# A change to a kernel

A Trainium2 kernel in Tile for eight cores. Each change is traced through the code before it is run; then its result is given, and at the end why.

## The inputs

From the reference program:

~~~python
kernel_name = 'mk_macaron_d1_jaxref_r2_359466'
~~~

The reference program's inputs, by name, type and shape, before any split over the cores:

~~~text
L0_attn_x: bfloat16 [8, 2048, 512]
L0_attn_Wa: bfloat16 [512, 512]
L0_attn_Wx: bfloat16 [512, 512]
L0_attn_ba: bfloat16 [512]
L0_attn_bx: bfloat16 [512]
L0_attn_Lam: bfloat16 [512]
L0_ffn_Wq: bfloat16 [512, 512]
L0_ffn_routers: bfloat16 [255, 512]
L0_ffn_leaf_keys: bfloat16 [256, 512]
L0_ffn_leaf_values: bfloat16 [256, 512]
L0_ffn_Wout_w: bfloat16 [512, 512]
L0_ffn_Wout_b: bfloat16 [512]
~~~

## The kernel

This version passes the check below.

~~~python
import math
import ml_dtypes
import numpy as np
import concourse.bass as bass
import concourse.tile as tile
from concourse import mybir
from concourse.libnrt import (
    PhysicalAddress,
    get_dma_mask_from_physical,
    logical_to_physical_core_id,
)
dt = mybir.dt
A = mybir.AluOpType
F = mybir.ActivationFunctionType
BF, FH, F32, I32 = dt.bfloat16, dt.float16, dt.float32, dt.int32
T = 2048
D = 512
EPS = 1e-5
LN8 = math.log(8.0)
CHUNKS = [256, 512, 512, 512, 256]
LAT = 0.2
def input_shard_spec():
    return {"L0_attn_x": (("core_a", "core_b", "hbm"), None, None)}
def _bitrev(v, bits):
    r = 0
    for _ in range(bits):
        r = (r << 1) | (v & 1)
        v >>= 1
    return r
def _tables():
    pa = np.zeros((128, 128), np.float32)
    pb = np.zeros((128, 128), np.float32)
    for l in range(7):
        for p in range(2**l):
            pa[2**l - 1 + _bitrev(p, l), 2**l + p] = 1.0
    for p in range(128):
        pb[_bitrev(p, 7), p] = 1.0
    p8 = np.zeros((256, 256), np.float32)
    s = 2.0**-9
    for p in range(128):
        left, right = _bitrev(p, 8), _bitrev(p + 128, 8)
        p8[left, p] = s
        p8[right, p] = s
        p8[right, 128 + p] = s
        p8[left, 128 + p] = -s
    ident = np.eye(128, dtype=np.float32)
    tab = np.concatenate([ident, pa, pb, p8[:128], p8[128:]], axis=1)
    return tab.astype(ml_dtypes.bfloat16)
class Buf:
    def __init__(self, pool, tag, shape, dtype, cap, tile_=None):
        self.pool, self.tag, self.shape, self.dtype, self.cap = pool, tag, shape, dtype, cap
        self.t = tile_
        self.users = 0
        self.placed = tile_ is not None
    def __getitem__(self, ix):
        if self.t is None:
            self.t = self.pool.tile(list(self.shape), self.dtype, name=self.tag, tag=self.tag, bufs=self.cap)
        return self.t[ix]
class Plan:
    def __init__(self):
        self.ops = []
        self.w, self.r = {}, {}
    def op(self, engs, fn, r=(), w=(), table=None, bias=0.0):
        o = dict(i=len(self.ops), engs=engs, fn=fn, table=table, bias=bias, deps=set(), succ=[])
        def norm(items):
            return [(it, None) if isinstance(it, Buf) else it for it in items]
        def over(d, b, part):
            m = d.get(id(b), {})
            return [e for p, e in m.items() if part is None or p is None or p == part]
        r, w = norm(r), norm(w)
        for b, p in r:
            for e in over(self.w, b, p):
                o["deps"].update(e)
        for b, p in w:
            for e in over(self.w, b, p) + over(self.r, b, p):
                o["deps"].update(e)
        for b, p in r:
            self.r.setdefault(id(b), {}).setdefault(p, set()).add(o["i"])
        for b, p in w:
            if p is None:
                self.r[id(b)] = {}
                self.w[id(b)] = {None: {o["i"]}}
            else:
                self.r.get(id(b), {}).pop(p, None)
                self.w.setdefault(id(b), {})[p] = {o["i"]}
        o["deps"].discard(o["i"])
        o["bufs"] = list({id(b): b for b, _ in r + w}.values())
        for b in o["bufs"]:
            b.users += 1
        self.ops.append(o)
        return o
    def schedule(self):
        ops = self.ops
        for o in ops:
            for d in o["deps"]:
                ops[d]["succ"].append(o["i"])
        for o in reversed(ops):
            c = min(o["engs"].values())
            o["prio"] = c + LAT + max([ops[j]["prio"] for j in o["succ"]], default=0.0)
        for o in ops:
            o["key"] = -(o["prio"] + o["bias"])
        nd = {o["i"]: len(o["deps"]) for o in ops}
        ready_at = {o["i"]: 0.0 for o in ops}
        cand = {o["i"] for o in ops if nd[o["i"]] == 0}
        engines = {e for o in ops for e in o["engs"]}
        free = {e: 0.0 for e in engines}
        used, freed_at = {}, {}
        left = {}
        table = "gen"
        order = []
        t = 0.0
        pending = []
        def backlog(a, o):
            return sum(
                ops[j]["engs"][a]
                for j in cand
                if j != o["i"] and a in ops[j]["engs"] and ready_at[j] <= t + 0.5 and (len(ops[j]["engs"]) == 1 or ops[j]["key"] < o["key"])
            )
        while cand:
            pending.sort(key=lambda z: z[0])
            while pending and pending[0][0] <= t + 1e-9:
                _, tag = pending.pop(0)
                used[tag] -= 1
            did = False
            for e in sorted(engines, key=lambda z: free[z]):
                if free[e] > t + 1e-9:
                    continue
                best = None
                for i in sorted(cand, key=lambda j: (ops[j]["key"], j)):
                    o = ops[i]
                    if e not in o["engs"] or ready_at[i] > t + 1e-9:
                        continue
                    need = {}
                    for b in o["bufs"]:
                        if not b.placed:
                            need[(b.tag, b.cap)] = need.get((b.tag, b.cap), 0) + 1
                    if any(used.get(tg, 0) + n > cap for (tg, cap), n in need.items()):
                        continue
                    c = o["engs"][e]
                    if any(max(free[a], t) + backlog(a, o) + ca + 0.3 < t + c for a, ca in o["engs"].items() if a != e):
                        continue
                    best = o
                    break
                if best is None:
                    continue
                o = best
                did = True
                c = o["engs"][e]
                if e == "A" and o["table"] and o["table"] != table:
                    c += 1.3
                    table = o["table"]
                for b in o["bufs"]:
                    if not b.placed:
                        b.placed = True
                        used[b.tag] = used.get(b.tag, 0) + 1
                        left[id(b)] = b.users
                end = t + c
                free[e] = end
                order.append((o, e, t, end))
                cand.discard(o["i"])
                for b in o["bufs"]:
                    if id(b) in left:
                        left[id(b)] -= 1
                        if left[id(b)] == 0:
                            pending.append((max(end, freed_at.get(id(b), 0)) + LAT, b.tag))
                        freed_at[id(b)] = max(end, freed_at.get(id(b), 0))
                for j in o["succ"]:
                    nd[j] -= 1
                    ready_at[j] = max(ready_at[j], end + LAT)
                    if nd[j] == 0:
                        cand.add(j)
            if not did:
                nxt = [ready_at[i] for i in cand if ready_at[i] > t + 1e-9]
                nxt += [f for f in free.values() if f > t + 1e-9] + [p[0] for p in pending if p[0] > t + 1e-9]
                if not nxt:
                    raise RuntimeError(f"plan stuck at {t}: {[(ops[i]['engs'], [b.tag for b in ops[i]['bufs']]) for i in cand]}")
                t = min(nxt)
        assert len(order) == len(ops)
        self.span = max(z[3] for z in order)
        return order
def kernel(tc, ins, outs):
    nc = tc.nc
    eng = {"V": nc.vector, "A": nc.scalar, "P": nc.gpsimd, "T": nc.tensor, "S": nc.sync}
    PE, S = nc.tensor, nc.scalar
    x = ins["L0_attn_x"]
    out = outs[0]
    table = nc.inline_tensor(_tables(), name="own_tables")
    nch = len(CHUNKS)
    starts = [sum(CHUNKS[:k]) for k in range(nch)]
    recv = nc.dram_tensor("own_recv", [7, T, D], BF)
    pl = Plan()
    op = pl.op
    def v2(n):
        return 0.07 + n * 0.00053
    def v4(n):
        return 0.07 + n * 0.00027
    def v1(n):
        return 0.07 + n * 0.00105
    def ap(n):
        return (n + 61) / 1200.0 + 0.02
    def asb(n):
        return (n + 112) / 1200.0 + 0.02
    def pt2(n):
        return 0.1 + n * 0.002
    def pts(n):
        return 0.2 + n * 0.00083
    def mm_(n, cnt=1):
        return cnt * max(0.027, n / 2000.0)
    with (
        tc.sbuf_pool(name="const", bufs=1) as cp,
        tc.sbuf_pool(name="work", bufs=1) as wp,
        tc.psum_pool(name="ps", bufs=1) as pp,
    ):
        def const(name, shape, d):
            return Buf(cp, name, shape, d, 1, cp.tile(list(shape), d, name=name))
        tab = const("tab", [128, 896], BF)
        identh = const("identh", [128, 128], FH)
        GT = const("GT", [128, 4, 256], BF)
        GTc = const("GTc", [128, 4, 256], BF)
        Wa = const("Wa", [128, 4, D], BF)
        Wx = const("Wx", [128, 4, D], BF)
        M = const("M", [128, 2, D], BF)
        Mc = const("Mc", [128, 2, D], BF)
        rm = const("rm", [128, 2], FH)
        onesd = const("onesd", [128, 1], BF)
        brow = const("brow", [1, D], BF)
        krow = const("krow", [1, 128], BF)
        vec = const("vec", [128, 3, 4], BF)
        hba = const("hba", [128, 4], F32)
        hbx = const("hbx", [128, 4], F32)
        cexp = const("cexp", [128, 4], F32)
        quarter = const("quarter", [128, 1], F32)
        ident = tab[:, 0:128]
        def big(tag, cap, d=BF):
            return Buf(wp, tag, [128, 4, 512], d, cap)
        def sm(tag, n, cap, d=F32):
            return Buf(wp, tag, [128, n], d, cap)
        def ps(d=F32, n=512):
            return Buf(pp, "ps", [128, n], d, 8)
        xs = []
        for k in range(nch):
            xs.append(Buf(wp, "x%d" % k, None, BF, 1, wp.tile([128, CHUNKS[k] // 128, 512], BF, name="x%d" % k)))
        Wq = Buf(wp, "tr", None, BF, 3, wp.tile([128, 4, 512], BF, name="Wq"))
        rt = Buf(wp, "ti", None, BF, 3, wp.tile([128, 4, 512], BF, name="rt"))
        Wo = Buf(wp, "at", None, BF, 3, wp.tile([128, 4, 512], BF, name="Wo"))
        def ld(q, done, buf, part, dst, src):
            eng[q].dma_start(out=dst, in_=src)
            op({"D%d" % len(pl.ops): done}, lambda e: None, w=[(buf, part) if part is not None else buf])
        def ldx(q, done, k):
            C, s0 = CHUNKS[k], starts[k]
            ld(q, done, xs[k], None, xs[k][:, :, :], x[0, s0 : s0 + C, :].rearrange("(j p) d -> p j d", p=128))
        ld("S", 2.5, rt, "r0", rt[0:127, 0, :], ins["L0_ffn_routers"][0:127, :])
        ld("A", 2.5, tab, None, tab[:, :], table[:, :])
        ld("S", 3.0, rt, "r1", rt[:, 1, :], ins["L0_ffn_routers"][127:255, :])
        ldx("A", 3.5, 0)
        ld("S", 5.0, Wq, None, Wq[:, :, :], ins["L0_ffn_Wq"].rearrange("(b p) d -> p b d", p=128))
        ld("A", 6.0, rt, "lv", rt[:, 2:4, :], ins["L0_ffn_leaf_values"].rearrange("(b p) d -> p b d", p=128))
        ld("S", 7.0, Wo, None, Wo[:, :, :], ins["L0_ffn_Wout_w"].rearrange("(b p) d -> p b d", p=128))
        with nc.allow_non_contiguous_dma("small vectors"):
            for i, nm in enumerate(("L0_attn_ba", "L0_attn_bx", "L0_attn_Lam")):
                ld("P", 9.0, vec, i, vec[:, i, :], ins[nm].rearrange("(b p) -> p b", p=128))
        ld("P", 9.0, brow, None, brow[:, :], ins["L0_ffn_Wout_b"].rearrange("(o d) -> o d", o=1))
        ldx("S", 9.0, 1)
        ld("A", 10.0, Wa, None, Wa[:, :, :], ins["L0_attn_Wa"].rearrange("(b p) d -> p b d", p=128))
        ld("A", 11.5, Wx, None, Wx[:, :, :], ins["L0_attn_Wx"].rearrange("(b p) d -> p b d", p=128))
        for k in range(2, nch):
            ldx("S", 11.5 + 1.5 * (k - 1), k)
        op({"V": 0.3}, lambda e: (e.memset(krow[:, :], 2.0**-8), e.memset(onesd[:, :], 1.0 / D), e.memset(quarter[:, :], 0.25)), w=[krow, onesd, quarter])
        def copy(e, dst, src):
            if e is S:
                e.copy(dst, src)
            else:
                e.tensor_copy(dst, src)
        op({"V": 0.11}, lambda e: e.tensor_copy(identh[:, :], ident), r=[tab], w=[identh])
        wmv = sm("wmv", 8, 1)
        wst = sm("wst", 24, 1)
        wnb = Buf(wp, "wnb", [128, 4], BF, 1)
        rT = Buf(wp, "t", [128, 4, 256], BF, 3)
        for b in range(4):
            p_ = ps()
            def f(e, b=b, p_=p_):
                e.matmul(p_[:, 0:128], lhsT=rt[0:127, 0, b * 128 : (b + 1) * 128], rhs=tab[0:127, 128:256], start=True, stop=True)
                e.matmul(p_[:, 128:256], lhsT=rt[:, 1, b * 128 : (b + 1) * 128], rhs=tab[:, 256:384], start=True, stop=True)
            op({"T": mm_(128, 4)}, f, r=[(rt, "r0"), (rt, "r1"), tab], w=[p_], bias=50)
            op({"A": ap(256), "V": v1(256)}, lambda e, b=b, p_=p_: copy(e, rT[:, b, :], p_[:, 0:256]), r=[p_], w=[(rT, b)], bias=50)
        for b in range(4):
            def f(e, b=b):
                e.bn_stats(wst[:, b * 6 : b * 6 + 6], Wq[:, b, :])
                e.bn_aggr(wmv[:, 2 * b : 2 * b + 2], wst[:, b * 6 : b * 6 + 6])
            op({"V": 0.7}, f, r=[Wq], w=[(wst, b), (wmv, b)])
        op({"V": 0.07}, lambda e: e.tensor_scalar(wnb[:, :], wmv[:, 0:8].rearrange("p (b t) -> p b t", t=2)[:, :, 0], -1.0, None, A.mult), r=[wmv], w=[wnb])
        for b in range(4):
            p_ = ps()
            def f(e, b=b, p_=p_):
                for q in range(4):
                    e.matmul(p_[:, 0:256], lhsT=Wq[:, q, b * 128 : (b + 1) * 128], rhs=rT[:, q, :], start=(q == 0), stop=(q == 3))
            op({"T": mm_(256, 6)}, f, r=[Wq, rT], w=[p_], bias=50)
            op({"A": ap(256), "V": v1(256)}, lambda e, b=b, p_=p_: copy(e, GT[:, b, :], p_[:, 0:256]), r=[p_], w=[(GT, b)], bias=50)
        for b in range(4):
            p_ = ps()
            def f(e, b=b, p_=p_):
                for q in range(4):
                    e.matmul(p_[:, 0:256], lhsT=Wq[:, q, b * 128 : (b + 1) * 128], rhs=rT[:, q, :], start=(q == 0), stop=False)
                for q in range(4):
                    e.matmul(p_[:, 0:256], lhsT=wnb[:, q : q + 1].broadcast_to([128, 128]), rhs=rT[:, q, :], start=False, stop=(q == 3))
            op({"T": mm_(256, 8)}, f, r=[Wq, rT, wnb], w=[p_])
            op({"A": ap(256), "V": v1(256)}, lambda e, b=b, p_=p_: copy(e, GTc[:, b, :], p_[:, 0:256]), r=[p_], w=[(GTc, b)])
        op({"V": 0.1}, lambda e: e.memset(GTc[:, :, 0:1], 1.0 / D), w=[GTc])
        lvT = Buf(wp, "t", [128, 4, 256], BF, 3)
        for b in range(4):
            p_ = ps()
            def f(e, b=b, p_=p_):
                for h in range(2):
                    e.matmul(p_[:, 0:256], lhsT=rt[:, 2 + h, b * 128 : (b + 1) * 128], rhs=tab[:, 384 + h * 256 : 640 + h * 256], start=(h == 0), stop=(h == 1))
            op({"T": mm_(256, 3)}, f, r=[(rt, "lv"), tab], w=[p_])
            op({"A": ap(256), "V": v1(256)}, lambda e, b=b, p_=p_: copy(e, lvT[:, b, :], p_[:, 0:256]), r=[p_], w=[(lvT, b)])
        WoT = big("s", 3)
        for h in range(2):
            p_ = ps(BF, 1024)
            def f(e, h=h, p_=p_):
                for bb in range(2):
                    for o in range(4):
                        b = 2 * h + bb
                        e.transpose(p_[:, bb * 512 + o * 128 : bb * 512 + (o + 1) * 128], Wo[:, o, b * 128 : (b + 1) * 128], ident)
            op({"T": mm_(128, 8)}, f, r=[Wo, tab], w=[p_])
            op({"V": 0.6, "A": ap(1024)}, lambda e, h=h, p_=p_: copy(e, WoT[:, 2 * h : 2 * h + 2, :], p_[:, :].rearrange("p (b c) -> p b c", b=2)), r=[p_], w=[(WoT, h)])
        mst = sm("mst", 12, 1)
        mmv = sm("mmv", 4, 1)
        for h in range(2):
            p_ = ps()
            def f(e, h=h, p_=p_):
                for b in range(4):
                    e.matmul(p_[:, :], lhsT=lvT[:, b, h * 128 : (h + 1) * 128], rhs=WoT[:, b, :], start=(b == 0), stop=(b == 3 and h == 1))
                if h == 0:
                    e.matmul(p_[:, :], lhsT=krow[:, :], rhs=brow[:, :], start=False, stop=True)
            op({"T": mm_(512, 5)}, f, r=[lvT, WoT, krow, brow], w=[p_])
            def g(e, h=h, p_=p_):
                e.bn_stats(mst[:, 6 * h : 6 * h + 6], p_[:, :])
                e.bn_aggr(mmv[:, 2 * h : 2 * h + 2], mst[:, 6 * h : 6 * h + 6])
            op({"V": 0.75}, g, r=[p_], w=[(mst, h), (mmv, h)])
            op({"A": ap(512)}, lambda e, h=h, p_=p_: e.copy(M[:, h, :], p_[:, :]), r=[p_], w=[(M, h)])
            op({"V": 0.65}, lambda e, h=h, p_=p_: e.tensor_scalar(Mc[:, h, :], p_[:, :], mmv[:, 2 * h : 2 * h + 1], None, A.subtract), r=[p_, (mmv, h)], w=[(Mc, h)])
        op({"V": 0.07}, lambda e: e.tensor_copy(rm[:, :], mmv[:, 0:4].rearrange("p (b t) -> p b t", t=2)[:, :, 0]), r=[mmv], w=[rm])
        l1, l2 = sm("l1", 4, 1), sm("l2", 4, 1)
        def f(e):
            e.tensor_scalar(hba[:, :], vec[:, 0, :], 0.5, None, A.mult)
            e.tensor_scalar(hbx[:, :], vec[:, 1, :], 0.5, None, A.mult)
            e.tensor_scalar(l2[:, :], vec[:, 2, :], 0.0, -0.5 * LN8, A.min, A.add)
        op({"V": 0.21}, f, r=[vec], w=[hba, hbx, l2])
        def f(e):
            e.activation(l1[:, :], vec[:, 2, :], F.Abs)
            e.activation(l1[:, :], l1[:, :], F.Exp, scale=-1.0)
            e.activation(l1[:, :], l1[:, :], F.Ln, bias=1.0)
        op({"A": 3.5}, f, r=[vec], w=[l1], bias=-20)
        op({"V": 0.07}, lambda e: e.tensor_tensor(cexp[:, :], l2[:, :], l1[:, :], A.subtract), r=[l1, l2], w=[cexp])
        def rsqrt(v, n, tag):
            h = sm(tag + "h", 4, 2, I32)
            y = sm(tag + "y", 4, 2)
            a = sm(tag + "a", 4, 2)
            c = {"V": 0.08}
            op(c, lambda e: e.tensor_scalar(h[:, :n], v[:, :n].bitcast(I32), 1, None, A.logical_shift_right), r=[v], w=[h])
            op(c, lambda e: e.tensor_scalar(y[:, :n].bitcast(I32), h[:, :n], -1.0, float(0x5F3759DF), A.mult, A.add), r=[h], w=[y])
            for _ in range(2):
                op(c, lambda e: e.scalar_tensor_tensor(a[:, :n], y[:, :n], -0.5, y[:, :n], A.mult, A.mult), r=[y], w=[a])
                op(c, lambda e: e.tensor_tensor(a[:, :n], a[:, :n], v[:, :n], A.mult), r=[a, v], w=[a])
                op(c, lambda e: e.scalar_tensor_tensor(y[:, :n], a[:, :n], 1.5, y[:, :n], A.add, A.mult), r=[a, y], w=[y])
            return y
        def stage_ln1(k):
            nj = CHUNKS[k] // 128
            xt = xs[k]
            st = sm("bst", 24, 2)
            mv = sm("mv", 8, nch)
            nm = sm("nm", 4, 2)
            for j in range(nj):
                def f(e, j=j):
                    e.bn_stats(st[:, 6 * j : 6 * j + 6], xt[:, j, :])
                    e.bn_aggr(mv[:, 2 * j : 2 * j + 2], st[:, 6 * j : 6 * j + 6])
                    e.tensor_scalar(nm[:, j : j + 1], mv[:, 2 * j : 2 * j + 1], -1.0, None, A.mult)
                op({"V": 0.77}, f, r=[(xt, j)], w=[(st, j), (mv, j), (nm, j)])
                def g(e, j=j):
                    if e is S:
                        e.activation(xt[:, j, :], xt[:, j, :], F.Identity, bias=nm[:, j : j + 1])
                    else:
                        e.tensor_scalar(xt[:, j, :], xt[:, j, :], mv[:, 2 * j : 2 * j + 1], None, A.subtract)
                op({"V": 0.26, "A": asb(512) + 0.09}, g, r=[(mv, j), (nm, j), (xt, j)], w=[(xt, j)])
            v = sm("v1", 4, 2)
            op({"V": 0.08}, lambda e: e.tensor_scalar(v[:, :nj], mv[:, : 2 * nj].rearrange("p (b t) -> p b t", t=2)[:, :, 1], 1.0, EPS, A.mult, A.add), r=[mv], w=[v])
            y = rsqrt(v, nj, "r1")
            hr = sm("hr1", 4, 3)
            op({"V": 0.08}, lambda e: e.tensor_scalar(hr[:, :nj], y[:, :nj], 0.5, None, A.mult), r=[y], w=[hr])
            xcT = big("xcT", 3)
            for h in range((nj + 1) // 2):
                w = min(2, nj - h * 2)
                p_ = ps(BF, 1024)
                def f(e, h=h, w=w, p_=p_):
                    for jj in range(w):
                        for b in range(4):
                            e.transpose(p_[:, b * 256 + jj * 128 : b * 256 + (jj + 1) * 128], xt[:, 2 * h + jj, b * 128 : (b + 1) * 128], ident)
                op({"T": mm_(128, 4 * w)}, f, r=[(xt, 2 * h + jj) for jj in range(w)] + [tab], w=[p_])
                def g(e, h=h, w=w, p_=p_):
                    copy(e, xcT[:, :, h * 256 : h * 256 + w * 128], p_[:, :].rearrange("p (b c) -> p b c", b=4)[:, :, : w * 128])
                op({"V": 0.07 + w * 0.27, "A": ap(512 * w)}, g, r=[p_], w=[(xcT, h)])
            return dict(mv=mv, hr=hr, xcT=xcT)
        def gate_z(k, xT, G, parts):
            nj = CHUNKS[k] // 128
            zs = []
            for h in range((nj + 1) // 2):
                z = ps()
                zs.append(z)
                w = min(2, nj - 2 * h)
                def f(e, h=h, w=w, z=z):
                    for jj in range(w):
                        j = 2 * h + jj
                        for b in range(4):
                            e.matmul(z[:, jj * 256 : (jj + 1) * 256], lhsT=xT[:, b, j * 128 : (j + 1) * 128], rhs=G[:, b, :], start=(b == 0), stop=(b == 3))
                op({"T": mm_(256, 4 * w)}, f, r=[(xT, h) if parts else xT, G], w=[z])
            return zs
        def tree(k, zs, hr):
            C = CHUNKS[k]
            nj = C // 128
            t = Buf(wp, "t", [128, 4, 256], FH, 3)
            f_ = Buf(wp, "f", [128, 4, 2, 128], FH, 3)
            U = Buf(wp, "U", [128, 4, 256], FH, 3)
            ua = Buf(wp, "ua", [128, 4, 64], FH, 2)
            ub = Buf(wp, "ub", [128, 4, 64], FH, 2)
            for j in range(nj):
                op({"A": ap(256) + 0.09}, lambda e, j=j: e.activation(t[:, j, :], zs[j // 2][:, (j % 2) * 256 : (j % 2 + 1) * 256], F.Tanh, scale=hr[:, j : j + 1]), r=[zs[j // 2], hr], w=[(t, j)], table="gen")
            for i, sg in ((0, -1.0), (1, 1.0)):
                op({"P": pts(nj * 128), "V": v4(nj * 128)}, lambda e, i=i, sg=sg: e.tensor_scalar(f_[:, :nj, i, :], t[:, :nj, 0:128], sg, 1.0, A.mult, A.add), r=[t], w=[(f_, i)])
            cur = f_
            for l in range(1, 7):
                n = 2**l
                dst = U if l == 6 else (ua if l % 2 else ub)
                def g(e, n=n, dst=dst, cur=cur):
                    c = f_[:, :nj, :, 1] if cur is f_ else cur[:, :nj, 0:n]
                    e.tensor_tensor(
                        dst[:, :nj, 0 : 2 * n].rearrange("p j (s n) -> p j s n", s=2),
                        c.unsqueeze(2).broadcast_to([128, nj, 2, n]),
                        f_[:, :nj, :, n : 2 * n],
                        A.mult,
                    )
                op({"V": v2(nj * 2 * n)}, g, r=[cur if cur is f_ else (cur, "a"), f_], w=[(dst, "a")])
                cur = dst
            op({"V": v2(nj * 128)}, lambda e: e.tensor_tensor(U[:, :nj, 128:256], U[:, :nj, 0:128], t[:, :nj, 128:256], A.mult), r=[(U, "a"), t], w=[(U, "b")])
            UT = Buf(wp, "UT", [128, 2, 512], FH, 3)
            p_ = ps(FH, 1024)
            for h in range(2):
                def g(e, h=h):
                    for j in range(nj):
                        e.transpose(p_[:, h * 512 + j * 128 : h * 512 + (j + 1) * 128], U[:, j, h * 128 : (h + 1) * 128], identh[:, :])
                op({"T": mm_(128, nj)}, g, r=[(U, "ab"[h]), identh], w=[(p_, h)])
            op({"A": ap(2 * C), "V": 0.07 + 2 * C * 0.00053}, lambda e: copy(e, UT[:, :, :C], p_[:, :].rearrange("p (h c) -> p h c", h=2)[:, :, :C]), r=[p_], w=[UT])
            return UT
        def squares(k, src, tagcap):
            C = CHUNKS[k]
            nj = C // 128
            sq = big("sq", tagcap)
            def fn(e, b):
                if e is S:
                    e.activation(sq[:, b, :C], src[:, b, :C], F.Square)
                else:
                    e.tensor_tensor(sq[:, b, :C], src[:, b, :C], src[:, b, :C], A.mult)
            for b in range(4):
                op({"P": pt2(C), "A": asb(C), "V": v2(C)}, lambda e, b=b: fn(e, b), r=[(src, b)], w=[(sq, b)])
            s2 = ps()
            def g(e):
                for j in range(nj):
                    for b in range(4):
                        e.matmul(s2[:, j : j + 1], lhsT=sq[:, b, j * 128 : (j + 1) * 128], rhs=onesd[:, :], start=(b == 0), stop=(b == 3))
            op({"T": 0.027 * 4 * nj}, g, r=[sq, onesd], w=[s2])
            return s2
        def stage_ffn1(k, ln):
            C = CHUNKS[k]
            nj = C // 128
            xcT, mv = ln["xcT"], ln["mv"]
            UT = tree(k, gate_z(k, xcT, GT, True), ln["hr"])
            x1T = big("x1T", 4)
            for b in range(4):
                p_ = ps()
                def f(e, b=b, p_=p_):
                    for h in range(2):
                        e.matmul(p_[:, :C], lhsT=Mc[:, h, b * 128 : (b + 1) * 128], rhs=UT[:, h, :C], start=(h == 0), stop=(h == 1))
                op({"T": mm_(C, 2)}, f, r=[Mc, UT], w=[p_])
                op({"V": v1(C)}, lambda e, b=b, p_=p_: e.tensor_tensor(x1T[:, b, :C], p_[:, :C], xcT[:, b, :C], A.add), r=[p_, xcT], w=[(x1T, b)])
            st = ps()
            def f(e):
                for j in range(nj):
                    for h in range(2):
                        e.matmul(st[:, j : j + 1], lhsT=UT[:, h, j * 128 : (j + 1) * 128], rhs=rm[:, h : h + 1], start=(h == 0), stop=(h == 1))
            op({"T": 0.027 * 2 * nj}, f, r=[UT, rm], w=[st])
            mean1 = sm("mean1", 4, 4)
            op({"V": 0.08}, lambda e: e.tensor_tensor(mean1[:, :nj], st[:, :nj], mv[:, : 2 * nj].rearrange("p (b t) -> p b t", t=2)[:, :, 0], A.add), r=[st, mv], w=[mean1])
            s2 = squares(k, x1T, 2)
            v = sm("v2", 4, 2)
            op({"V": 0.08}, lambda e: e.tensor_scalar(v[:, :nj], s2[:, :nj], 1.0, EPS, A.mult, A.add), r=[s2], w=[v])
            y = rsqrt(v, nj, "r2")
            rb = sm("rb", 4, 2, BF)
            op({"V": 0.08}, lambda e: e.tensor_copy(rb[:, :nj], y[:, :nj]), r=[y], w=[rb])
            bc = ps()
            def f(e):
                for j in range(nj):
                    e.matmul(bc[:, j * 128 : (j + 1) * 128], lhsT=rb[:, j : j + 1].broadcast_to([128, 128]), rhs=ident, start=True, stop=True)
            op({"T": mm_(128, nj)}, f, r=[rb, tab], w=[bc])
            B = sm("B", 512, 2, BF)
            op({"A": ap(C), "V": v1(C)}, lambda e: copy(e, B[:, :C], bc[:, :C]), r=[bc], w=[B])
            xn = big("xn", 3, FH)
            for h in range(2):
                op({"V": v2(2 * C)}, lambda e, h=h: e.tensor_tensor(xn[:, 2 * h : 2 * h + 2, :C], x1T[:, 2 * h : 2 * h + 2, :C], B[:, :C].unsqueeze(1).broadcast_to([128, 2, C]), A.mult), r=[x1T, B], w=[(xn, h)])
            return dict(mean1=mean1, x1T=x1T, xn=xn)
        ys = []
        def stage_lru(k, f1):
            C = CHUNKS[k]
            xn, x1T = f1["xn"], f1["x1T"]
            tr, ti, at = big("tr", 3, FH), big("ti", 3, FH), big("at", 3, FH)
            s = big("s", 3, FH)
            yt = big("y", 2, FH)
            x2T = big("x2T", 3)
            for W, hb_, dst in ((Wa, hba, tr), (Wx, hbx, ti)):
                for m in range(4):
                    p_ = ps()
                    def f(e, m=m, p_=p_, W=W):
                        for b in range(4):
                            e.matmul(p_[:, :C], lhsT=W[:, b, m * 128 : (m + 1) * 128], rhs=xn[:, b, :C], start=(b == 0), stop=(b == 3))
                    op({"T": mm_(C, 4)}, f, r=[W, xn], w=[p_])
                    op({"A": ap(C) + 0.09}, lambda e, m=m, p_=p_, hb_=hb_, dst=dst: e.activation(dst[:, m, :C], p_[:, :C], F.Tanh, bias=hb_[:, m : m + 1], scale=0.5), r=[p_, hb_], w=[(dst, m)], table="gen")
            for m in range(4):
                op({"A": asb(C) + 0.09}, lambda e, m=m: e.activation(at[:, m, :C], tr[:, m, :C], F.Exp, bias=cexp[:, m : m + 1], scale=-0.5 * LN8), r=[(tr, m), cexp], w=[(at, m)], table="gen")
                op({"P": pt2(C), "V": v2(C)}, lambda e, m=m: e.tensor_tensor(s[:, m, :C], at[:, m, :C], at[:, m, :C], A.mult), r=[(at, m)], w=[(s, m)])
            op({"A": asb(4 * C) + 0.09}, lambda e: e.activation(s[:, :, :C], s[:, :, :C], F.Sqrt, bias=quarter[:, :], scale=-0.25), r=[s, quarter], w=[s], table="sqrt")
            for h in range(2):
                hs = slice(2 * h, 2 * h + 2)
                op({"P": pts(2 * C), "V": v4(2 * C)}, lambda e, hs=hs: e.tensor_scalar(ti[:, hs, :C], ti[:, hs, :C], 1.0, 1.0, A.mult, A.add), r=[(ti, 2 * h), (ti, 2 * h + 1)], w=[(ti, 2 * h), (ti, 2 * h + 1)])
                op({"V": v2(2 * C)}, lambda e, hs=hs: e.tensor_tensor(ti[:, hs, :C], ti[:, hs, :C], xn[:, hs, :C], A.mult), r=[(ti, 2 * h), (ti, 2 * h + 1), xn], w=[(ti, 2 * h), (ti, 2 * h + 1)])
            for m in range(4):
                op({"V": v2(C), "P": pt2(C)}, lambda e, m=m: e.tensor_tensor(s[:, m, :C], s[:, m, :C], ti[:, m, :C], A.mult), r=[(s, m), (ti, m)], w=[(s, m)])
                def f(e, m=m):
                    init = 0.0 if k == 0 else ys[k - 1][:, m, CHUNKS[k - 1] - 1 : CHUNKS[k - 1]]
                    e.tensor_tensor_scan(yt[:, m, :C], at[:, m, :C], s[:, m, :C], init, A.mult, A.add)
                op({"V": 0.07 + C * 0.0021}, f, r=[(at, m), (s, m)] + ([(ys[k - 1], m)] if k else []), w=[(yt, m)])
                op({"V": v2(C), "P": pt2(C)}, lambda e, m=m: e.tensor_tensor(x2T[:, m, :C], x1T[:, m, :C], yt[:, m, :C], A.add), r=[(x1T, m), (yt, m)], w=[(x2T, m)])
            ys.append(yt)
            return x2T
        def stage_ffn2(k, f1, x2T):
            C = CHUNKS[k]
            nj = C // 128
            mean1 = f1["mean1"]
            s2 = squares(k, x2T, 2)
            zs = gate_z(k, x2T, GTc, False)
            v = sm("v3", 4, 2)
            m3 = sm("m3", 4, 2)
            for h, z in enumerate(zs):
                w = min(2, nj - 2 * h)
                def f(e, h=h, z=z, w=w):
                    e.tensor_copy(m3[:, 2 * h : 2 * h + w], z[:, :].rearrange("p (j n) -> p j n", j=2)[:, :w, 0])
                op({"V": 0.08}, f, r=[z], w=[(m3, h)])
            op({"V": 0.08}, lambda e: e.scalar_tensor_tensor(v[:, :nj], m3[:, :nj], -1.0, m3[:, :nj], A.mult, A.mult), r=[m3], w=[v])
            op({"V": 0.08}, lambda e: e.scalar_tensor_tensor(v[:, :nj], s2[:, :nj], EPS, v[:, :nj], A.add, A.add), r=[s2, v], w=[v])
            y = rsqrt(v, nj, "r3")
            hr = sm("hr3", 4, 2)
            op({"V": 0.08}, lambda e: e.tensor_scalar(hr[:, :nj], y[:, :nj], 0.5, None, A.mult), r=[y], w=[hr])
            UT = tree(k, zs, hr)
            o = big("o", 3)
            for j in range(nj):
                p_ = ps()
                def f(e, j=j, p_=p_):
                    for h in range(2):
                        e.matmul(p_[:, :], lhsT=UT[:, h, j * 128 : (j + 1) * 128], rhs=M[:, h, :], start=(h == 0), stop=False)
                    for b in range(4):
                        e.matmul(p_[:, b * 128 : (b + 1) * 128], lhsT=x2T[:, b, j * 128 : (j + 1) * 128], rhs=ident, start=False, stop=(b == 3))
                op({"T": mm_(512, 3)}, f, r=[UT, M, x2T, tab], w=[p_])
                def g(e, j=j, p_=p_):
                    if e is S:
                        e.activation(o[:, j, :], p_[:, :], F.Identity, bias=mean1[:, j : j + 1])
                    else:
                        e.tensor_scalar(o[:, j, :], p_[:, :], mean1[:, j : j + 1], None, A.add)
                op({"A": ap(512) + 0.09, "V": 0.65}, g, r=[p_, mean1], w=[(o, j)])
            return o
        with tc.collective(
            replica_groups=[list(range(8))],
            shared_outs=[recv[:, :, :]],
            sems=nch,
            entry_for_body_only=False,
        ) as cc:
            outq = Buf(None, "outq", None, None, 9, 0)
            def send(k, o):
                C, s0 = CHUNKS[k], starts[k]
                nj = C // 128
                def f(e):
                    for arm in tc.SwitchCoreId([mybir.EngineType.Pool, mybir.EngineType.SP], n=128):
                        rank = arm.logical % 8
                        base = arm.logical - rank
                        me = int(arm)
                        if rank == 0:
                            if k == 0:
                                cc.wait_entry_barrier(synchronizes=[])
                            inc = 0
                            for r in range(1, 8):
                                src = logical_to_physical_core_id(base + r)
                                inc += bin(get_dma_mask_from_physical(src, me)).count("1")
                            cc.wait_inc(cc.sems[k], inc, acquire=[recv[:, s0 : s0 + C, :]])
                            nc.sync.dma_start(
                                out=out[0, s0 : s0 + C, :].rearrange("(j p) d -> p j d", p=128),
                                in_=o[:, :nj, :],
                            )
                            nc.sync.dma_start(out=out[1:8, s0 : s0 + C, :], in_=recv[:, s0 : s0 + C, :])
                        else:
                            dst = logical_to_physical_core_id(base)
                            pa = PhysicalAddress.from_phys(dst, node_id=arm.pa.node_id)
                            cc.remote_dma(
                                recv[rank - 1, s0 : s0 + C, :].rearrange("(j p) d -> p j d", p=128),
                                o[:, :nj, :],
                                remote_sem=cc.sems[k],
                                pid=pa.pnc,
                                routing_id=pa.rid,
                                dma_engine_mask=get_dma_mask_from_physical(me, dst),
                            )
                b = Buf(None, "sent%d" % k, None, None, 9, 0)
                op({"P": 0.5}, f, r=[o], w=[b])
                b2 = Buf(None, "arrived%d" % k, None, None, 9, 0)
                op({"L%d" % k: 5.0 + 5.0 * C / 512}, lambda e: None, r=[b], w=[b2])
                op({"out": 13.0 * C / 512}, lambda e: None, r=[b2], w=[outq])
            for k in range(nch):
                ln = stage_ln1(k)
                f1 = stage_ffn1(k, ln)
                x2T = stage_lru(k, f1)
                send(k, stage_ffn2(k, f1, x2T))
            order = pl.schedule()
            print("PLANSPAN", pl.span)
            with tc.manual_schedule():
                for o, e, _, _ in order:
                    o["fn"](eng.get(e))
~~~

## The check

Each version is built for the chip and then run in the instruction-level simulator with its race detector on. The run must end, and the outputs must be finite and agree with the reference within bounds. A version can fail by a data race, a semaphore race, a deadlock, NaN or inf, wrong values, a read of memory that it has not written, or a refusal by the build. The simulator fills memory that was never written with NaN and refuses most reads of bytes that still belong to an earlier tile. Tile gives a tile its slot at its first write; tiles of one tag take their slots in the order in which the code first writes them, while other ready work may be reordered; a deadlock over slots is found when the kernel is built. The race detector takes semaphore waits and drains, with what follows from them, as order. Queue order serves between TensorE's matmuls and transposes, except in the row-tile case below; on another engine it does not order a compute instruction's write after an earlier compute instruction's read, whatever the distance. It also counts as data races, when nothing orders them, two engines on one PSUM bank and 32-partition quadrant, reads included; two matmuls from different row tiles of one tiling mode into one bank and quadrant; and two Pool instructions in which different Q7 cores both read or both write the same 16 partitions, the cores being counted from each operand's start partition. A wait on an engine's compute instruction covers its earlier compute instructions. Most reads of SBUF or PSUM bytes last written under another tensor's name are refused, padding included.

## Change 1, to the kernel above

~~~diff
--- before.py
+++ after.py
@@ -19,6 +19,8 @@
 LN8 = math.log(8.0)
 CHUNKS = [256, 512, 512, 512, 256]
 LAT = 0.2
+BIAS = {}
+COST = {"V": 0.0, "A": 0.0, "P": 0.0}
 def input_shard_spec():
     return {"L0_attn_x": (("core_a", "core_b", "hbm"), None, None)}
 def _bitrev(v, bits):
@@ -51,7 +53,7 @@
         self.pool, self.tag, self.shape, self.dtype, self.cap = pool, tag, shape, dtype, cap
         self.t = tile_
         self.users = 0
-        self.placed = tile_ is not None
+        self.placed = self.fixed = tile_ is not None
     def __getitem__(self, ix):
         if self.t is None:
             self.t = self.pool.tile(list(self.shape), self.dtype, name=self.tag, tag=self.tag, bufs=self.cap)
@@ -59,9 +61,10 @@
 class Plan:
     def __init__(self):
         self.ops = []
+        self.stage = "prep"
         self.w, self.r = {}, {}
     def op(self, engs, fn, r=(), w=(), table=None, bias=0.0):
-        o = dict(i=len(self.ops), engs=engs, fn=fn, table=table, bias=bias, deps=set(), succ=[])
+        o = dict(i=len(self.ops), stage=self.stage, engs=engs, fn=fn, table=table, bias=bias, deps=set(), succ=[])
         def norm(items):
             return [(it, None) if isinstance(it, Buf) else it for it in items]
         def over(d, b, part):
@@ -92,13 +95,17 @@
     def schedule(self):
         ops = self.ops
         for o in ops:
+            o["succ"] = []
+            for b in o["bufs"]:
+                b.placed = b.fixed
+        for o in ops:
             for d in o["deps"]:
                 ops[d]["succ"].append(o["i"])
         for o in reversed(ops):
             c = min(o["engs"].values())
             o["prio"] = c + LAT + max([ops[j]["prio"] for j in o["succ"]], default=0.0)
         for o in ops:
-            o["key"] = -(o["prio"] + o["bias"])
+            o["key"] = -(o["prio"] + o["bias"] + BIAS.get(o["stage"], 0.0))
         nd = {o["i"]: len(o["deps"]) for o in ops}
         ready_at = {o["i"]: 0.0 for o in ops}
         cand = {o["i"] for o in ops if nd[o["i"]] == 0}
@@ -137,7 +144,7 @@
                     if any(used.get(tg, 0) + n > cap for (tg, cap), n in need.items()):
                         continue
                     c = o["engs"][e]
-                    if any(max(free[a], t) + backlog(a, o) + ca + 0.3 < t + c for a, ca in o["engs"].items() if a != e):
+                    if any(max(free[a], t) + backlog(a, o) + ca + COST[a] + 0.3 < t + c + COST[e] for a, ca in o["engs"].items() if a != e):
                         continue
                     best = o
                     break
@@ -353,18 +360,16 @@
             e.activation(l1[:, :], l1[:, :], F.Ln, bias=1.0)
         op({"A": 3.5}, f, r=[vec], w=[l1], bias=-20)
         op({"V": 0.07}, lambda e: e.tensor_tensor(cexp[:, :], l2[:, :], l1[:, :], A.subtract), r=[l1, l2], w=[cexp])
-        def rsqrt(v, n, tag):
-            h = sm(tag + "h", 4, 2, I32)
+        def rsqrt(v, n, tag, out, scale):
             y = sm(tag + "y", 4, 2)
             a = sm(tag + "a", 4, 2)
+            k1 = math.sqrt(3.0 * scale / 8.0)
             c = {"V": 0.08}
-            op(c, lambda e: e.tensor_scalar(h[:, :n], v[:, :n].bitcast(I32), 1, None, A.logical_shift_right), r=[v], w=[h])
-            op(c, lambda e: e.tensor_scalar(y[:, :n].bitcast(I32), h[:, :n], -1.0, float(0x5F3759DF), A.mult, A.add), r=[h], w=[y])
-            for _ in range(2):
-                op(c, lambda e: e.scalar_tensor_tensor(a[:, :n], y[:, :n], -0.5, y[:, :n], A.mult, A.mult), r=[y], w=[a])
-                op(c, lambda e: e.tensor_tensor(a[:, :n], a[:, :n], v[:, :n], A.mult), r=[a, v], w=[a])
-                op(c, lambda e: e.scalar_tensor_tensor(y[:, :n], a[:, :n], 1.5, y[:, :n], A.add, A.mult), r=[a, y], w=[y])
-            return y
+            op(c, lambda e: e.tensor_scalar(y[:, :n].bitcast(I32), v[:, :n].bitcast(I32), -0.5, float(0x5F3759DF), A.mult, A.add), r=[v], w=[y])
+            op(c, lambda e: e.scalar_tensor_tensor(a[:, :n], y[:, :n], k1, v[:, :n], A.mult, A.mult), r=[y, v], w=[a])
+            op(c, lambda e: e.tensor_tensor(a[:, :n], a[:, :n], y[:, :n], A.mult), r=[a, y], w=[a])
+            op(c, lambda e: e.scalar_tensor_tensor(a[:, :n], a[:, :n], -10.0 * scale / 8.0 / k1, a[:, :n], A.add, A.mult), r=[a], w=[a])
+            op(c, lambda e: e.scalar_tensor_tensor(out[:, :n], a[:, :n], 15.0 * scale / 8.0, y[:, :n], A.add, A.mult), r=[a, y], w=[out])
         def stage_ln1(k):
             nj = CHUNKS[k] // 128
             xt = xs[k]
@@ -375,8 +380,10 @@
                 def f(e, j=j):
                     e.bn_stats(st[:, 6 * j : 6 * j + 6], xt[:, j, :])
                     e.bn_aggr(mv[:, 2 * j : 2 * j + 2], st[:, 6 * j : 6 * j + 6])
-                    e.tensor_scalar(nm[:, j : j + 1], mv[:, 2 * j : 2 * j + 1], -1.0, None, A.mult)
-                op({"V": 0.77}, f, r=[(xt, j)], w=[(st, j), (mv, j), (nm, j)])
+                    if j % 2:
+                        e.tensor_scalar(nm[:, j - 1 : j + 1], mv[:, 2 * j - 2 : 2 * j + 2].rearrange("p (b t) -> p b t", t=2)[:, :, 0], -1.0, None, A.mult)
+                op({"V": 0.70 + 0.07 * (j % 2)}, f, r=[(xt, j)] + ([(mv, j - 1)] if j % 2 else []), w=[(st, j), (mv, j)] + ([(nm, j - 1), (nm, j)] if j % 2 else []))
+            for j in range(nj):
                 def g(e, j=j):
                     if e is S:
                         e.activation(xt[:, j, :], xt[:, j, :], F.Identity, bias=nm[:, j : j + 1])
@@ -385,9 +392,8 @@
                 op({"V": 0.26, "A": asb(512) + 0.09}, g, r=[(mv, j), (nm, j), (xt, j)], w=[(xt, j)])
             v = sm("v1", 4, 2)
             op({"V": 0.08}, lambda e: e.tensor_scalar(v[:, :nj], mv[:, : 2 * nj].rearrange("p (b t) -> p b t", t=2)[:, :, 1], 1.0, EPS, A.mult, A.add), r=[mv], w=[v])
-            y = rsqrt(v, nj, "r1")
             hr = sm("hr1", 4, 3)
-            op({"V": 0.08}, lambda e: e.tensor_scalar(hr[:, :nj], y[:, :nj], 0.5, None, A.mult), r=[y], w=[hr])
+            rsqrt(v, nj, "r1", hr, 0.5)
             xcT = big("xcT", 3)
             for h in range((nj + 1) // 2):
                 w = min(2, nj - h * 2)
@@ -493,9 +499,8 @@
             s2 = squares(k, x1T, 2)
             v = sm("v2", 4, 2)
             op({"V": 0.08}, lambda e: e.tensor_scalar(v[:, :nj], s2[:, :nj], 1.0, EPS, A.mult, A.add), r=[s2], w=[v])
-            y = rsqrt(v, nj, "r2")
             rb = sm("rb", 4, 2, BF)
-            op({"V": 0.08}, lambda e: e.tensor_copy(rb[:, :nj], y[:, :nj]), r=[y], w=[rb])
+            rsqrt(v, nj, "r2", rb, 1.0)
             bc = ps()
             def f(e):
                 for j in range(nj):
@@ -555,9 +560,8 @@
                 op({"V": 0.08}, f, r=[z], w=[(m3, h)])
             op({"V": 0.08}, lambda e: e.scalar_tensor_tensor(v[:, :nj], m3[:, :nj], -1.0, m3[:, :nj], A.mult, A.mult), r=[m3], w=[v])
             op({"V": 0.08}, lambda e: e.scalar_tensor_tensor(v[:, :nj], s2[:, :nj], EPS, v[:, :nj], A.add, A.add), r=[s2, v], w=[v])
-            y = rsqrt(v, nj, "r3")
             hr = sm("hr3", 4, 2)
-            op({"V": 0.08}, lambda e: e.tensor_scalar(hr[:, :nj], y[:, :nj], 0.5, None, A.mult), r=[y], w=[hr])
+            rsqrt(v, nj, "r3", hr, 0.5)
             UT = tree(k, zs, hr)
             o = big("o", 3)
             for j in range(nj):
@@ -620,9 +624,13 @@
                 op({"L%d" % k: 5.0 + 5.0 * C / 512}, lambda e: None, r=[b], w=[b2])
                 op({"out": 13.0 * C / 512}, lambda e: None, r=[b2], w=[outq])
             for k in range(nch):
+                pl.stage = "ln1.%d" % k
                 ln = stage_ln1(k)
+                pl.stage = "ffn1.%d" % k
                 f1 = stage_ffn1(k, ln)
+                pl.stage = "lru.%d" % k
                 x2T = stage_lru(k, f1)
+                pl.stage = "ffn2.%d" % k
                 send(k, stage_ffn2(k, f1, x2T))
             order = pl.schedule()
             print("PLANSPAN", pl.span)
~~~

### Trace

1. Hunks in order.
 - Globals `BIAS = {}` and `COST` with keys V, A, P, all zero.
 - `Buf` gains `fixed`; `Plan` gains `stage`, and each op dict records it.
 - `schedule` resets `succ` and `placed`, and adds `BIAS.get(...)` to the key and `COST` to the engine comparison.
 - `rsqrt` loses tag `h`, the shift and the two Newton rounds; it gains `out`, `scale` and `k1`, and writes `out` itself.
 - `stage_ln1` negates means two at a time into `nm`, and moves the centring ops into a second loop.
 - The three callers pass `hr`, `rb`, `hr` as `out` and lose their last op.
 - `pl.stage = ...` labels are set in the chunk loop. No PSUM tile, semaphore or DMA line changes.

2. Does the reset in `schedule` destroy state that construction set? `o["succ"] = []` runs before the loop that fills it, and it was `[]` already. `b.placed = b.fixed` gives True for constants, for `xs`, `Wq`, `rt`, `Wo`, and for the dummies: `Buf(None, "outq", None, None, 9, 0)` has `tile_=0`, and `0 is not None` is True. Lazy buffers get False, their value at that moment. `used` and `left` are local. Nothing differs.

3. Can `COST[a]` or `COST[e]` raise a KeyError for engines T, D0, L0 or out? The expression is evaluated only for an `a` that passes `if a != e`. Ops on T, D*, L* or out have one engine, so the generator has no trip. Ops with several engines use only V, A and P: `{"A","V"}`, `{"P","V"}`, `{"P","A","V"}`. The keys cover these, and zeros leave the comparison as it was. With `BIAS` empty the key is also as before, so plan order moves only because ops were removed or regrouped.

4. Is the new polynomial the reciprocal root? Let t = v·y². First `a = (y*k1)*v`, then `a*y` = k1·t. Then `(a - 10s/(8 k1))*a` = k1²t² - (10s/8)t, and k1² = 3s/8. Last, `(a + 15s/8)*y` = s·y·(15/8 - 10/8 t + 3/8 t²). At t = 1 the bracket is 1, so `out` is s/√v. Scale 0.5 replaces the old multiply by 0.5 for `hr1` and `hr3`; scale 1.0 replaces the copy into `rb`. The algebra holds.

5. Is one round accurate enough? The 0x5F3759DF seed is off by at most about 3.4%. The cubic step leaves about 2.5·0.034³ ≈ 1e-4 relative. `rb` is bf16, whose rounding is about 2e-3 to 4e-3, and the other two results scale a tanh argument computed from bf16 operands. An error of 1e-4 is lost beneath those.

6. Does the seed survive without the shift? `y.bitcast(I32) = v.bitcast(I32) * -0.5 + 0x5F3759DF`. The Trainium skill says, on its VectorE page, that compute is fp32 and integer operands are converted, exact only below 2^24. For v = 1.0 the bits are 1065353216; half is 532676608, and the sum is about 1064786400, a float near 0.966. Input rounding is at most 64 units for bits of this size, halved; the constant and the sum are each off by at most 64. Against a mantissa of 2^23 units that is about 2e-5, far below the seed's own error. Could -0.5 be turned into an integer because the input is int32? The skill's page on scalar operands says an instruction immediate is fp32 whatever the other scalar's dtype. The mult/add pair is arithmetic, not raw-bit mode. The result is positive and below 2^31, so the int32 store is in range.

7. Are the operands legal? All are SBUF tiles from partition 0, so two-input ops start in one quadrant. `scalar_tensor_tensor(a, a, c, a, add, mult)` reads and writes the same elements at the same addresses, exact overlap rather than shifted. `out` is fp32 or bf16 in SBUF; this is an elementwise result and not an accumulation. The PSUM rules are not touched.

8. Are same-engine reads after writes ordered? The skill warns that the DRAIN does not make a VectorE read of a just-written `[P,1]` safe. Tile tracks accesses per tile and generates the semaphores, and `manual_schedule` only replaces issue order here. Plan edges match the accesses: `r=[v]`, `[y, v]`, `[a, y]`, `[a]`, `[a, y]`, with `w` on y, a, a, a, out. The parameter named `out` shadows the kernel's output only inside `rsqrt`; `send` still closes over `outs[0]`.

9. `nm`, by hand. For nj = 2: j=0 writes `mv[:, 0:2]`; j=1 writes `mv[:, 2:4]`, then reads `mv[:, 0:4]` as (2, 2) taking index 0, and writes `nm[:, 0:2]`. For nj = 4: j=3 reads `mv[:, 4:8]`, so means 2 and 3 go to `nm[:, 2:4]`. All `CHUNKS` give nj 2 or 4, so no odd tail is left unwritten. The read of `mv` for j-1 is declared by `(mv, j - 1)`.

10. Could a centring op read `nm` before the pair's write? `g` declares `(nm, j)`, and its op is created after every stats op, so `over(self.w, ...)` finds the odd op for both j of a pair. Had `g` stayed in the first loop, the j=0 edge would have been missing; the split `for j in range(nj):` closes that. `g` also declares `(xt, j)` as a write after the stats op's read, and each `f` and `g` binds `j=j`.

11. Can slots now jam, in the plan or in the build? `nm` (cap 2) is placed at j=1 instead of j=0. Its holders wait only for the chunk's remaining stats ops and its centring ops, which place no new buffer, so they drain. `r1y` and `r1a` (cap 2) may wait for `hr1` (cap 3), placed at the last op. The old chain held `y` for `hr` as well; now `a` is held too, yet `a` goes only to a chunk that already holds a `y`. `hr1` frees after four tanh ops, which need `z` and `t` and no `r1*` tile. No cycle appears. `order` is appended with every user of a freed tile ahead of its successor's first write, since `pending` is filled only once `left` reaches 0; Tile's slots therefore follow a feasible line.

12. Might shorter VectorE chains shift the greedy plan into its "plan stuck" error through the 8 PSUM tiles? Gate banks are freed by tanh after `hr` and `t`, and the chain to `hr` is now shorter. The exact order cannot be derived by hand, so a small doubt remains.

13. Weighing. The riskiest new accesses are the int32 read of `v` with immediate -0.5, closed by fp32 immediates and conversion, and the paired `nm` write, closed by even nj and the second loop. Residual doubt lies in the reshaped greedy order and in the single-round tolerance. The forecast is that the build completes and the outputs agree.

Verdict before the run: it passes the check (chance of passing: 88 in 100).

### Result

The version passed the check.

## Why change 1 passed

A near version read memory that it had not written, or went out of bounds:

~~~text
concourse.bass_interp.WorkerFailure: Worker process crashed during simulation: 1 (exit code 1), 2 (exit code 1), 3 (exit code 1), 4 (exit code 1), 5 (exit code 1), 6 (exit code 1), 7 (exit code 1), 8 (exit code 1)
Worker 1 raised RuntimeError: Attempt to read data for sbuf tensor mv_164 (id: 33) accessed memory that's partially uninitialized
(The other workers' errors are in this exception's `raised`, and on stderr.)
~~~

From that version to this one:

~~~diff
--- before.py
+++ after.py
@@ -21,4 +21,5 @@
 LAT = 0.2
 BIAS = {}
+COST = {"V": 0.0, "A": 0.0, "P": 0.0}
 def input_shard_spec():
     return {"L0_attn_x": (("core_a", "core_b", "hbm"), None, None)}
@@ -144,5 +145,5 @@
                         continue
                     c = o["engs"][e]
-                    if any(max(free[a], t) + backlog(a, o) + ca + 0.3 < t + c for a, ca in o["engs"].items() if a != e):
+                    if any(max(free[a], t) + backlog(a, o) + ca + COST[a] + 0.3 < t + c + COST[e] for a, ca in o["engs"].items() if a != e):
                         continue
                     best = o
@@ -382,5 +383,5 @@
                     if j % 2:
                         e.tensor_scalar(nm[:, j - 1 : j + 1], mv[:, 2 * j - 2 : 2 * j + 2].rearrange("p (b t) -> p b t", t=2)[:, :, 0], -1.0, None, A.mult)
-                op({"V": 0.70 + 0.07 * (j % 2)}, f, r=[(xt, j)], w=[(st, j), (mv, j)] + ([(nm, j - 1), (nm, j)] if j % 2 else []))
+                op({"V": 0.70 + 0.07 * (j % 2)}, f, r=[(xt, j)] + ([(mv, j - 1)] if j % 2 else []), w=[(st, j), (mv, j)] + ([(nm, j - 1), (nm, j)] if j % 2 else []))
             for j in range(nj):
                 def g(e, j=j):
~~~

The fragile place is the odd-j stats op in `stage_ln1`. It now reads both means of a pair through `mv[:, 2 * j - 2 : 2 * j + 2]`, and the even-j op writes half of those bytes. Under `tc.manual_schedule()` the ops are emitted in the order that `Plan.schedule` picks, and only the declared `r` and `w` make plan edges. The line that holds is `r=[(xt, j)] + ([(mv, j - 1)] if j % 2 else [])`: it makes the even op a predecessor, so its `bn_aggr` is emitted first.

The near version declared only `r=[(xt, j)]`. There the two ops of a pair have the same kind of successors (centring, the `v1` op and the `mean1` op), but the odd op costs 0.77 against 0.70. With `prio = c + LAT + max(...)` the odd op then ranks ahead, and it reads the even op's columns before anything wrote them. The message says just this: `mv_164` "partially uninitialized". That the first pair is the one reported is likely; the message does not name it.

The rule comes from the code: a cross-part read must be declared to the plan. In the kernel before the change each stats op read only its own `mv` columns, and the ops that read across them (`v1`, `mean1`) declare the whole `mv`. The `COST` values are zero and change no choice. The new `rsqrt` chain declares each of its reads.

On a chip. No chip run of this version is shown, and a pass in the simulator leaves that open.

The trace in hindsight. Step 9 decided it: "The read of `mv` for j-1 is declared by `(mv, j - 1)`." It did not follow what happens without that edge, namely that the odd op's larger cost puts it first. Step 10 correctly closed the matching `nm` question.

Step 11 is false in "`hr1` frees after four tanh ops": `for j in range(nj)` gives two for the 256-row chunks and four for the 512-row ones. The slot argument is unaffected.

The other numbers recount correctly: 1597463007 - 532676608 = 1064786399, and 2.5·0.034³ ≈ 1e-4. The pass settles for this checker the doubts of step 12 on a stuck plan and of step 13 on tolerance. No step rested on left-out lines.

To carry over. When a per-part op in a hand-declared dependency plan is widened to read a neighbouring part, check that the neighbour is in its declared reads, since emission follows those declarations and the priorities rather than source order.
